# A change to a kernel

A Trainium2 kernel in Tile for eight cores. Each change is traced through the code before it is run; then its result is given, and at the end why.

## The inputs

From the reference program:

~~~python
kernel_name = 'mk_seq_postln_d1_jaxref_r8_7f47a7'
~~~

The reference program's inputs, by name, type and shape, before any split over the cores:

~~~text
L0_attn_x_BSE: bfloat16 [4, 1024, 128]
L0_attn_w_q: bfloat16 [128, 16, 64]
L0_attn_w_k: bfloat16 [128, 16, 64]
L0_attn_w_v: bfloat16 [128, 16, 64]
L0_attn_w_o: bfloat16 [128, 16, 64]
L0_ffn_W_exp: bfloat16 [128, 512]
L0_ffn_b_exp: bfloat16 [512]
L0_ffn_up_weights: bfloat16 [9, 256, 2, 2]
L0_ffn_up_bias: bfloat16 [512]
L0_ffn_down_weights: bfloat16 [9, 256, 2, 2]
L0_ffn_W_con: bfloat16 [512, 128]
L0_ffn_b_con: bfloat16 [128]
L0_ffn_down_bias: bfloat16 [128]
~~~

## The kernel

This version passes the check below.

~~~python
from contextlib import ExitStack
import concourse.bass as bass
from concourse import mybir
from concourse.libnrt import PhysicalAddress, get_dma_mask_from_physical, logical_to_physical_core_id
from concourse.masks import make_identity
BF = mybir.dt.bfloat16
F32 = mybir.dt.float32
I32 = mybir.dt.int32
ALU = mybir.AluOpType
ACT = mybir.ActivationFunctionType
AX = mybir.AxisListType
PSUM = bass.MemoryType.PSUM
EPS = 1e-5
EROOT = (0.03564453125, (128 * EPS) ** 0.5 - 0.03564453125)
RG = [list(range(8))]
def input_shard_spec():
    return {
        "L0_attn_x_BSE": (("core_a", "core_b"), None, None),
        "L0_attn_w_q": (None, "hbm", None),
        "L0_attn_w_k": (None, "hbm", None),
        "L0_attn_w_v": (None, "hbm", None),
        "L0_attn_w_o": (None, "hbm", None),
    }
def kernel(tc, ins, outs):
    nc = tc.nc
    out = outs[0]
    x = ins["L0_attn_x_BSE"]
    with ExitStack() as es:
        cst = es.enter_context(tc.tile_pool(name="cst", bufs=1))
        wrk = es.enter_context(tc.tile_pool(name="wrk", bufs=4))
        ptp = es.enter_context(tc.tile_pool(name="ptp", bufs=6))
        sps = es.enter_context(tc.tile_pool(name="sps", bufs=2, space=PSUM))
        ops = es.enter_context(tc.tile_pool(name="ops", bufs=2, space=PSUM))
        mps = es.enter_context(tc.tile_pool(name="mps", bufs=2, space=PSUM))
        def misc(name="misc", dt=F32):
            nmisc[0] += 1
            early = nmisc[0] <= 10 and nmisc[0] % 2 == 0
            return (ops if early else mps).tile([128, 512] if dt == F32 else [128, 1024], dt, name=name, tag="o" if early else "misc")
        nmisc = [0]
        ident = cst.tile([128, 128], BF, name="ident")
        make_identity(nc, ident[:])
        xk = cst.tile([128, 8, 128], BF, name="xk")
        wq = cst.tile([128, 512], BF, name="wq")
        wk = cst.tile([128, 512], BF, name="wk")
        wv = cst.tile([128, 512], BF, name="wv")
        wo = cst.tile([128, 512], BF, name="wo")
        def load_heads(eng, dst, key):
            eng.dma_start(out=dst[:], in_=ins[key][:, :, :].rearrange("e h k -> e (h k)"))
        nc.sync.dma_start(out=xk[:, 0:2, :], in_=x[0, 0:256, :].rearrange("(j p) d -> p j d", p=128))
        load_heads(nc.scalar, wk, "L0_attn_w_k")
        load_heads(nc.sync, wq, "L0_attn_w_q")
        load_heads(nc.scalar, wv, "L0_attn_w_v")
        nc.sync.dma_start(out=xk[:, 2:8, :], in_=x[0, 256:1024, :].rearrange("(j p) d -> p j d", p=128))
        load_heads(nc.sync, wo, "L0_attn_w_o")
        rank = nc.sync.partition_id()
        pid = nc.partition_id()
        par = pid % 2
        chunk = pid // 2
        other = chunk * 2 + (1 - par)
        nc.scalar.preload_act_table(ACT.Exp)
        wz = cst.tile([128, 128], BF, name="wz")
        nc.vector.memset(wz[:], 0.0)
        va = cst.tile([128, 8, 8, 65], BF, name="va")
        nc.gpsimd.memset(va[:, :, :, 64:65], 1.0)
        bw = [ins["L0_ffn_up_weights"], ins["L0_ffn_down_weights"]]
        wst = [cst.tile([128, 2, 2 ** s * 4], BF, name=f"wst{s}") for s in range(7)]
        for s in range(7):
            r = 2 ** s
            n = 64 // r
            for side in range(2):
                src = bw[side][s, bass.ds(chunk * 64, 64), :, :].rearrange("(n w) a b -> n (w a b)", w=r)
                nc.sync.dma_start(out=wst[s][:, side, :], in_=src.unsqueeze(1).to_broadcast([n, 2 * r, 4 * r]))
        w7 = cst.tile([128, 2, 2, 4], BF, name="w7")
        w8 = cst.tile([128, 2, 2, 4], BF, name="w8")
        for side in range(2):
            nc.sync.dma_start(out=w7[:, side, :, :], in_=bw[side][7, :, :, :].rearrange("(n p) a b -> p n (a b)", p=128))
            nc.sync.dma_start(out=w8[:, side, :, :], in_=bw[side][8, :, :, :].rearrange("(n p) a b -> p n (a b)", p=128))
        wexp = cst.tile([128, 128], BF, name="wexp")
        nc.sync.dma_start(out=wexp[:], in_=ins["L0_ffn_W_exp"][:, bass.ds(chunk * 128, 128)])
        wcon = cst.tile([128, 4, 128], BF, name="wcon")
        nc.sync.dma_start(out=wcon[:], in_=ins["L0_ffn_W_con"][:, :].rearrange("(c p) d -> p c d", p=128))
        bexp = cst.tile([128, 1], BF, name="bexp")
        upb = cst.tile([128, 4], BF, name="upb")
        brow = cst.tile([128, 129], BF, name="brow")
        nc.gpsimd.memset(brow[:], 0.0)
        nc.gpsimd.memset(brow[0:1, 128:129], EROOT[0])
        nc.gpsimd.memset(brow[32:33, 128:129], EROOT[1])
        with nc.allow_non_contiguous_dma(reason="small bias columns"):
            nc.sync.dma_start(out=bexp[:], in_=ins["L0_ffn_b_exp"][bass.ds(chunk * 128, 128)].rearrange("(p o) -> p o", o=1))
            nc.sync.dma_start(out=upb[:], in_=ins["L0_ffn_up_bias"][:].rearrange("(c p) -> p c", p=128))
        nc.sync.dma_start(out=brow[0:1, 0:128], in_=ins["L0_ffn_b_con"][:].rearrange("(o d) -> o d", o=1))
        nc.sync.dma_start(out=brow[1:2, 0:128], in_=ins["L0_ffn_down_bias"][:].rearrange("(o d) -> o d", o=1))
        cent = cst.tile([128, 128], BF, name="cent")
        nc.gpsimd.tensor_scalar(out=cent[:], in0=ident[:], scalar1=1.0, scalar2=-1.0 / 128, op0=ALU.mult, op1=ALU.add)
        hcent = cst.tile([128, 128], BF, name="hcent")
        nc.gpsimd.tensor_scalar(out=hcent[:], in0=ident[:], scalar1=0.5, scalar2=-1.0 / 256, op0=ALU.mult, op1=ALU.add)
        nhalf = cst.tile([128, 4], F32, name="nhalf")
        nc.gpsimd.memset(nhalf[:], -0.5)
        ones2 = cst.tile([128, 128], BF, name="ones2")
        nc.gpsimd.memset(ones2[:], 1.0)
        xT = cst.tile([128, 1024], BF, name="xT")
        qT = cst.tile([128, 4, 1024], BF, name="qT")
        kT = cst.tile([128, 4, 1024], BF, name="kT")
        def evac(eng, dst, src):
            if eng == "a":
                nc.scalar.copy(dst, src)
            else:
                nc.vector.tensor_copy(dst, src)
        def proj_x(t, eng):
            ps = misc("xtp", BF)
            for b in range(2):
                nc.tensor.transpose(ps[:, b * 128:(b + 1) * 128], xk[:, 2 * t + b, :], ident[:])
            evac(eng, xT[:, 256 * t:256 * t + 256], ps[:, 0:256])
        def proj_qk(t, w, dst, hp0, n, eng):
            ps = misc("qkp")
            for i in range(n):
                hp = hp0 + i
                nc.tensor.matmul(ps[:, i * 256:(i + 1) * 256], lhsT=w[:, hp * 128:(hp + 1) * 128], rhs=xT[:, 256 * t:256 * t + 256], start=True, stop=True)
            evac(eng, dst[:, hp0:hp0 + n, 256 * t:256 * t + 256], ps[:, 0:n * 256].rearrange("p (n q) -> p n q", n=n))
        def proj_v(j, eng):
            ps = misc("vp")
            nc.tensor.matmul(ps[:], lhsT=xT[:, j * 128:(j + 1) * 128], rhs=wv[:], start=True, stop=True)
            evac(eng, va[:, j, :, 0:64], ps[:].rearrange("p (h k) -> p h k", h=8))
        woT = cst.tile([128, 4, 128], BF, name="woT")
        def proj_wo():
            ps = misc("wop")
            for c in range(4):
                nc.tensor.matmul(ps[:, c * 128:(c + 1) * 128], lhsT=wo[:, c * 128:(c + 1) * 128], rhs=cent[:], start=True, stop=True)
            nc.vector.tensor_copy(woT[:].rearrange("p a b -> p (a b)"), ps[:])
        def projections(t):
            e = "v"
            return [
                lambda: proj_x(t, e),
                lambda: proj_qk(t, wq, qT, 0, 2, e),
                lambda: proj_qk(t, wk, kT, 0, 2, e),
                lambda: proj_v(2 * t, e),
                lambda: proj_v(2 * t + 1, e),
                lambda: proj_qk(t, wq, qT, 2, 2, e),
                lambda: proj_qk(t, wk, kT, 2, 2, e),
            ]
        class Unit:
            pass
        units = []
        for t in range(4):
            for hp in range(4):
                order = list(range(t))
                order.insert(0 if t == 1 and hp == 3 else min(t, 1), None)
                for k, jp in enumerate(order):
                    u = Unit()
                    u.t, u.hp, u.jp = t, hp, jp
                    u.diag = jp is None
                    u.first = k == 0
                    u.last = k == t
                    units.append(u)
        def s_mm(u):
            t, hp = u.t, u.hp
            ps = sps.tile([128, 2, 512], F32, name="s", tag="s")
            p = ptp.tile([128, 2, 512], BF, name="pt", tag="pt")
            def mm(dst, hh, j, q0, n):
                r0 = hh * 64
                nc.tensor.matmul(dst, lhsT=kT[r0:r0 + 64, hp, j * 128:(j + 1) * 128], rhs=qT[r0:r0 + 64, hp, q0:q0 + n], start=True, stop=True, skip_group_check=True)
            if u.diag:
                for hh in range(2):
                    mm(ps[:, hh, 0:256], hh, 2 * t, 256 * t, 256)
                for hh in range(2):
                    mm(ps[:, hh, 256:384], hh, 2 * t + 1, 256 * t + 128, 128)
                nc.scalar.activation(p[:, :, 0:384], ps[:, :, 0:384], ACT.Exp, scale=0.125)
                pm = p[:].rearrange("p h (b q) -> p h b q", q=128)[:, :, 0::2, :]
                nc.gpsimd.affine_select(out=pm, in_=pm, pattern=[[0, 2], [0, 2], [1, 128]], compare_op=ALU.is_ge, fill=0.0, base=0, channel_multiplier=-1)
            else:
                for b in range(2):
                    for hh in range(2):
                        mm(ps[:, hh, b * 256:(b + 1) * 256], hh, 2 * u.jp + b, 256 * t, 256)
                nc.scalar.activation(p[:], ps[:], ACT.Exp, scale=0.125)
            u.p = p
        rall = cst.tile([128, 4, 4, 2, 2], F32, name="rall")
        ot = [cst.tile([128, 4, 256], BF, name=f"ot{t}") for t in range(2)]
        obox = {}
        def av_mm(u):
            t, hp = u.t, u.hp
            if u.first:
                obox[(t, hp)] = ops.tile([128, 512], F32, name="o", tag="o")
            o = obox[(t, hp)][:, 0:260].rearrange("p (a b c) -> p a b c", a=2, b=2)
            blocks = []
            for hh in range(2):
                if u.diag:
                    blocks += [(0, hh, 2 * t, 0), (1, hh, 2 * t, 128), (1, hh, 2 * t + 1, 256)]
                else:
                    blocks += [(qt, hh, 2 * u.jp + b, b * 256 + qt * 128) for b in range(2) for qt in range(2)]
            for i, (qt, hh, j, c0) in enumerate(blocks):
                nc.tensor.matmul(o[:, qt, hh, :], lhsT=u.p[:, hh, c0:c0 + 128], rhs=va[:, j, 2 * hp + hh, :], start=(u.first and i == 0), stop=u.last, skip_group_check=True)
            if u.last:
                r = rall[:, t, hp, :, :]
                nc.vector.reciprocal(r, o[:, :, :, 64])
                on = wrk.tile([128, 2, 2, 64], BF, name="on", tag="on")
                nc.vector.tensor_tensor(out=on[:], in0=o[:, :, :, 0:64], in1=r.unsqueeze(3).to_broadcast([128, 2, 2, 64]), op=ALU.mult)
                u.on = on
        def o_transpose(*us):
            ps = misc("otp", BF)
            for i, u in enumerate(us):
                for qt in range(2):
                    nc.tensor.transpose(ps[:, i * 256 + qt * 128:i * 256 + (qt + 1) * 128], u.on[:, qt, :, :].rearrange("p h k -> p (h k)"), ident[:])
            t, hp, n = us[0].t, us[0].hp, len(us)
            nc.vector.tensor_copy(ot[t % 2][:, hp:hp + n, :].rearrange("p a b -> p (a b)"), ps[:, 0:n * 256])
        ysend = [cst.tile([128, 128], BF, name=f"ysend{t}") for t in range(4)]
        yrecv = [cst.tile([128, 8, 128], BF, name=f"yrecv{t}") for t in range(3)]
        ylast = cst.tile([128, 128], BF, name="ylast")
        fown = cst.tile([128, 2], BF, name="fown")
        nc.gpsimd.memset(fown[:], 0.0)
        flast = cst.tile([128, 8, 2], BF, name="flast")
        yown = [cst.tile([128, 128], F32, name=f"yown{t}") for t in range(4)]
        pre = [cst.tile([128, 129], F32, name=f"pre{t}") for t in range(4)]
        for t in range(4):
            nc.gpsimd.memset(pre[t][:, 128:129], (128 * EPS) ** 0.5)
        x1T = cst.tile([128, 512], BF, name="x1T")
        fsend = cst.tile([128, 512], BF, name="fsend")
        frecv = cst.tile([128, 8, 512], BF, name="frecv")
        fevery = cst.tile([128, 8, 512], BF, name="fevery")
        fcount = cst.tile([1, 1], I32, name="fcount")
        fm = cst.tile([128, 1], BF, name="fm")
        onec = cst.tile([128, 1], BF, name="onec")
        nc.gpsimd.memset(onec[:], 1.0)
        wsend = cst.tile([128, 260], BF, name="wsend")
        nc.gpsimd.memset(wsend[:], 0.0)
        wall = cst.tile([128, 8, 260], BF, name="wall")
        every = [cst.tile([128, 8, 128], BF, name=f"every{t}") for t in range(4)]
        for t in range(4):
            nc.vector.memset(every[t][:], 0.0)
        class Norm:
            def __init__(self, srcs):
                n = self.n = len(srcs)
                self.srcs = srcs
                self.st = wrk.tile([128, n, 6], F32, name="st", tag=f"st{n}")
                self.mv = wrk.tile([128, n, 2], F32, name="mv", tag=f"mv{n}")
                self.ve = wrk.tile([128, n], F32, name="ve", tag=f"ve{n}")
                self.rs = wrk.tile([128, n], F32, name="rs", tag=f"rs{n}")
            def stats(self, i):
                nc.vector.bn_stats(out=self.st[:, i, :], in_=self.srcs[i])
            def aggr(self, i):
                nc.vector.bn_aggr(out=self.mv[:, i, :], in_=self.st[:, i, :])
            def rstd(self):
                nc.vector.tensor_scalar_add(self.ve[:], self.mv[:, :, 1], EPS)
                nc.gpsimd.tensor_tensor(self.rs[:], self.ve[:], nhalf[:, 0:self.n], op=ALU.pow)
            def apply(self, i, dst):
                nc.vector.tensor_scalar(out=dst, in0=self.srcs[i], scalar1=self.mv[:, i, 0:1], scalar2=self.rs[:, i:i + 1], op0=ALU.subtract, op1=ALU.mult)
        class CNorm:
            def __init__(self, srcs):
                n = self.n = len(srcs)
                self.srcs = srcs
                self.sq = wrk.tile([128, n], F32, name="sq", tag=f"sq{n}")
                self.rs = wrk.tile([128, n], F32, name="rs", tag=f"rs{n}")
            def square(self, i, on_act):
                if on_act:
                    junk = wrk.tile([128, 129], BF, name="junk", tag="junka")
                    nc.scalar.activation(junk[:], self.srcs[i], ACT.Square, accum_out=self.sq[:, i:i + 1])
                else:
                    junk = wrk.tile([128, 129], BF, name="junk", tag="junkv")
                    nc.vector.scalar_tensor_tensor(out=junk[:], in0=self.srcs[i], scalar=1.0, in1=self.srcs[i], op0=ALU.mult, op1=ALU.mult, accum_out=self.sq[:, i:i + 1])
            def rstd(self):
                nc.gpsimd.tensor_tensor(self.rs[:], self.sq[:], nhalf[:, 0:self.n], op=ALU.pow)
            def apply(self, i, dst):
                nc.vector.tensor_scalar(out=dst, in0=self.srcs[i][:, 0:128], scalar1=self.rs[:, i:i + 1], scalar2=128 ** 0.5, op0=ALU.mult, op1=ALU.mult)
        def ln_stats(srcs):
            a = Norm(srcs)
            for i in range(a.n):
                a.stats(i)
            for i in range(a.n):
                a.aggr(i)
            a.rstd()
            return a
        def ln_apply(a, dsts):
            for i, d in enumerate(dsts):
                a.apply(i, d)
        with tc.collective(replica_groups=RG, shared_outs=[wall[:]] + [b[:] for b in yrecv[:3]] + [e[:] for e in every] + [frecv[:], fevery[:], ylast[:], flast[:]], sems=12) as cc:
            def bcast(dst, src, k):
                inc = cc.remote_dma_broadcast_einops(dst[:], src[:], remote_sem=cc.sems[k], repeat="R p f -> S p R f")
                cc.wait_inc(cc.sems[k], inc, acquire=[dst[:]])
            def route(arm, rank):
                phys = logical_to_physical_core_id(arm.logical - arm.logical % 8 + rank, arm.node_id_4)
                pa = PhysicalAddress.from_phys(phys, node_id=arm.node_id_4)
                return dict(pid=pa.pnc, routing_id=pa.rid, dma_engine_mask=get_dma_mask_from_physical(int(arm) % 128, phys))
            def arrivals(arm, ranks):
                me = int(arm) % 128
                base = arm.logical - arm.logical % 8
                return sum(get_dma_mask_from_physical(logical_to_physical_core_id(base + r, arm.node_id_4), me).bit_count() for r in ranks)
            def y_mm(y, t, hp):
                for qt in range(2):
                    yq = y[:, qt * 128:(qt + 1) * 128]
                    if hp is None:
                        lh = xT[:, 256 * t:256 * t + 256].rearrange("p (q two) -> p two q", two=2)[:, qt, :]
                        nc.tensor.matmul(yq, lhsT=lh, rhs=hcent[:], start=(qt == 0), stop=False, skip_group_check=True)
                    else:
                        lh = ot[t % 2][:, hp, :].rearrange("p (q two) -> p two q", two=2)[:, qt, :]
                        nc.tensor.matmul(yq, lhsT=lh, rhs=woT[:, hp, :], start=False, stop=(hp == 3), skip_group_check=True)
            def finish_t(t):
                y = misc("y")
                y_mm(y, t, None)
                for hp in range(4):
                    y_mm(y, t, hp)
                send_t(t, y)
                nc.vector.tensor_copy(yown[t][:], y[:, bass.ds(par * 128, 128)])
            def flags():
                rf = rall[:].rearrange("p t a b c -> p (t a b c)")
                g1 = wrk.tile([128, 64], F32, name="g1", tag="g1")
                g2 = wrk.tile([128, 64], F32, name="g2", tag="g2")
                nc.vector.tensor_scalar(out=g1[:], in0=rf, scalar1=1e-30, scalar2=None, op0=ALU.is_ge)
                nc.vector.scalar_tensor_tensor(out=g2[:], in0=rf, scalar=1e30, in1=g1[:], op0=ALU.is_le, op1=ALU.mult)
                nc.vector.tensor_reduce(out=fown[:, 0:1], in_=g2[:], axis=AX.X, op=ALU.min)
            def send_t(t, y):
                nc.vector.tensor_copy(ysend[t][:], y[:, bass.ds((1 - par) * 128, 128)])
                bcast(yrecv[t], ysend[t], t)
            def swap_last(y):
                nc.vector.tensor_copy(ysend[3][:], y[:, bass.ds((1 - par) * 128, 128)])
                nc.vector.tensor_copy(yown[3][:], y[:, bass.ds(par * 128, 128)])
                for arm in tc.SwitchCoreId([mybir.EngineType.Pool]):
                    peer = arm.logical % 8 ^ 1
                    cc.remote_dma(ylast[:], ysend[3][:], remote_sem=cc.sems[3], **route(arm, peer))
                    cc.wait_inc(cc.sems[3], arrivals(arm, [peer]), acquire=[ylast[:]])
                flags()
                bcast(flast, fown, 11)
            def recv_last():
                nc.vector.tensor_tensor(out=pre[3][:, 0:128], in0=yown[3][:], in1=ylast[:], op=ALU.add)
            def recv_t(t):
                nc.vector.tensor_tensor(out=pre[t][:, 0:128], in0=yown[t][:], in1=yrecv[t][:, bass.ds(other, 1), :].rearrange("p o d -> p (o d)"), op=ALU.add)
            def store(t, eng):
                ov = out[:, :, :].rearrange("b (t p two) d -> t p b (two d)", t=4, two=2)
                eng.dma_start(out=ov[t], in_=every[t][:].rearrange("p (b two) d -> p b (two d)", two=2))
            n1 = {}
            def norm1_stats():
                a = n1[0] = CNorm([pre[t][:] for t in range(3)])
                for t in range(3):
                    a.square(t, False)
                a.rstd()
            def count_flags():
                ps = misc("cnt")
                nc.tensor.matmul(ps[0:1, 0:1], lhsT=fm[:], rhs=onec[:], start=True, stop=True)
                nc.vector.tensor_copy(fcount[:], ps[0:1, 0:1])
            def exact_attention():
                qrow = cst.tile([128, 1], F32, name="qrow")
                krow = cst.tile([128, 1024], F32, name="krow")
                pen = cst.tile([128, 2, 1024], F32, name="pen")
                sf = cst.tile([128, 1024], F32, name="sf")
                pf = cst.tile([128, 1024], BF, name="pf")
                ptf = cst.tile([128, 8, 128], BF, name="ptf")
                qs = cst.tile([128, 256], BF, name="qs")
                ks = cst.tile([128, 1024], BF, name="ks")
                vs = cst.tile([128, 8, 2, 64], BF, name="vs")
                ws = cst.tile([128, 128], BF, name="ws")
                xs = cst.tile([128, 256], BF, name="xs")
                onf = cst.tile([128, 2, 64], BF, name="onf")
                otf = cst.tile([128, 128], BF, name="otf")
                yall = cst.tile([128, 4, 2, 128], F32, name="yall")
                sc = cst.tile([128, 4], F32, name="sc")
                ya = cst.tile([128, 4, 128], F32, name="ya")
                gf = cst.tile([128, 4, 512], BF, name="gf")
                gs = cst.tile([128, 5, 128], BF, name="gs")
                ofa = cst.tile([128, 512], BF, name="ofa")
                nc.gpsimd.iota(krow[:], pattern=[[1, 1024]], base=0, channel_multiplier=0, allow_small_or_imprecise_dtypes=True)
                nc.gpsimd.iota(qrow[:], pattern=[[0, 1]], base=0, channel_multiplier=2, allow_small_or_imprecise_dtypes=True)
                def rows(ap, qt):
                    return ap.rearrange("p (q two) -> p two q", two=2)[:, qt, :]
                for ti in range(4):
                    nc.vector.tensor_copy(xs[:], xT[:, bass.ds(ti * 256, 256)])
                    for qt in range(2):
                        y = misc("yf")
                        nc.tensor.matmul(y[:, 0:128], lhsT=rows(xs[:], qt), rhs=hcent[:], start=True, stop=True)
                        nc.vector.tensor_copy(yall[:, bass.ds(ti, 1), qt, :].rearrange("p o d -> p (o d)"), y[:, 0:128])
                        nc.vector.tensor_scalar(out=pen[:, qt, :], in0=krow[:], scalar1=qrow[:], scalar2=-3e38, op0=ALU.is_gt, op1=ALU.mult)
                        nc.vector.tensor_scalar(out=qrow[:], in0=qrow[:], scalar1=float(1 if qt == 0 else 255), scalar2=None, op0=ALU.add)
                    for hi in range(4):
                        nc.vector.tensor_copy(qs[:], qT[:, bass.ds(hi, 1), bass.ds(ti * 256, 256)].rearrange("p o q -> p (o q)"))
                        nc.vector.tensor_copy(ks[:], kT[:, bass.ds(hi, 1), :].rearrange("p o q -> p (o q)"))
                        nc.vector.tensor_copy(vs[:], va[:, :, bass.ds(hi * 2, 2), 0:64])
                        nc.vector.tensor_copy(ws[:], woT[:, bass.ds(hi, 1), :].rearrange("p o q -> p (o q)"))
                        for qt in range(2):
                            for hh in range(2):
                                r0 = hh * 64
                                ps = sps.tile([128, 2, 512], F32, name="s", tag="s")
                                for b in range(2):
                                    nc.tensor.matmul(ps[:, b, :], lhsT=rows(qs[r0:r0 + 64, :], qt), rhs=ks[r0:r0 + 64, b * 512:(b + 1) * 512], start=True, stop=True)
                                nc.vector.tensor_tensor(out=sf[:], in0=ps[:].rearrange("p a b -> p (a b)"), in1=pen[:, qt, :], op=ALU.add)
                                nc.vector.tensor_reduce(out=sc[:, 0:1], in_=sf[:], axis=AX.X, op=ALU.max)
                                nc.vector.tensor_scalar(out=sc[:, 1:2], in0=sc[:, 0:1], scalar1=-0.125, scalar2=None, op0=ALU.mult)
                                nc.scalar.activation(pf[:], sf[:], ACT.Exp, scale=0.125, bias=sc[:, 1:2], accum_out=sc[:, 2:3])
                                nc.vector.reciprocal(sc[:, 3:4], sc[:, 2:3])
                                pp = misc("ptp", BF)
                                for j in range(8):
                                    nc.tensor.transpose(pp[:, j * 128:(j + 1) * 128], pf[:, j * 128:(j + 1) * 128], ident[:])
                                nc.vector.tensor_copy(ptf[:].rearrange("p j q -> p (j q)"), pp[:])
                                po = misc("po")
                                for j in range(8):
                                    nc.tensor.matmul(po[:, 0:64], lhsT=ptf[:, j, :], rhs=vs[:, j, hh, :], start=(j == 0), stop=(j == 7))
                                nc.vector.tensor_scalar(out=onf[:, hh, :], in0=po[:, 0:64], scalar1=sc[:, 3:4], scalar2=None, op0=ALU.mult)
                            pt = misc("otf", BF)
                            nc.tensor.transpose(pt[:, 0:128], onf[:].rearrange("p h k -> p (h k)"), ident[:])
                            nc.vector.tensor_copy(otf[:], pt[:, 0:128])
                            y = misc("yf")
                            nc.tensor.matmul(y[:, 0:128], lhsT=otf[:], rhs=ws[:], start=True, stop=True)
                            yd = yall[:, bass.ds(ti, 1), qt, :].rearrange("p o d -> p (o d)")
                            nc.vector.tensor_tensor(out=yd, in0=y[:, 0:128], in1=yd, op=ALU.add)
                nc.vector.tensor_copy(fsend[:].rearrange("p (t d) -> p t d", t=4), yall[:, :, bass.ds(1 - par, 1), :].rearrange("p t o d -> p t (o d)"))
                bcast(frecv, fsend, 9)
                nc.vector.tensor_tensor(
                    out=ya[:],
                    in0=yall[:, :, bass.ds(par, 1), :].rearrange("p t o d -> p t (o d)"),
                    in1=frecv[:, bass.ds(other, 1), :].rearrange("p o (t d) -> p t (o d)", t=4),
                    op=ALU.add,
                )
                for ti in range(4):
                    src = ya[:, bass.ds(ti, 1), :].rearrange("p o d -> p (o d)")
                    x1b = wrk.tile([128, 128], BF, name="x1b", tag="x1b")
                    ln_apply(ln_stats([src]), [x1b[:]])
                    ps = misc("x1p", BF)
                    nc.tensor.transpose(ps[:, 0:128], x1b[:], ident[:])
                    nc.vector.tensor_copy(x1T[:, bass.ds(ti * 128, 128)], ps[:, 0:128])
                for b in range(4):
                    ps = misc("fup")
                    nc.tensor.matmul(ps[:], lhsT=wup[:, b * 128:(b + 1) * 128], rhs=x1T[:], start=True, stop=True)
                    nc.scalar.activation(gf[:, b, :], ps[:], ACT.Gelu, bias=bup[:, b:b + 1])
                for ti in range(4):
                    nc.vector.tensor_copy(gs[:, 0:4, :], gf[:, :, bass.ds(ti * 128, 128)])
                    nc.vector.tensor_copy(gs[:, 4, :], x1T[:, bass.ds(ti * 128, 128)])
                    z = misc("zf")[:, 0:128]
                    nc.tensor.matmul(z, lhsT=ones2[:], rhs=brow[:, 0:128], start=True, stop=False)
                    nc.tensor.matmul(z, lhsT=gs[:, 4, :], rhs=cent[:], start=False, stop=False)
                    for b in range(4):
                        nc.tensor.matmul(z, lhsT=gs[:, b, :], rhs=wall[:, 2 * b, 130:258], start=False, stop=(b == 3))
                    ln_apply(ln_stats([z]), [ofa[:, bass.ds(ti * 128, 128)]])
                bcast(fevery, ofa, 10)
                for t in range(4):
                    nc.vector.tensor_copy(every[t][:], fevery[:, :, t * 128:(t + 1) * 128])
                    store(t, nc.gpsimd)
            def norm1_apply(a):
                x1 = wrk.tile([128, a.n, 128], BF, name="x1b", tag=f"x1b{a.n}")
                for i in range(a.n):
                    a.apply(i, x1[:, i, :])
                a.x1 = x1
            def norm1_tr(a, t):
                ps = misc("x1p", BF)
                for i in range(a.n):
                    nc.tensor.transpose(ps[:, i * 128:(i + 1) * 128], a.x1[:, i, :], ident[:])
                nc.vector.tensor_copy(x1T[:, t * 128:(t + a.n) * 128], ps[:, 0:a.n * 128])
            kk = cst.tile([128, 2, 2, 2, 2, 2], F32, name="kk")
            prep = {}
            def ffn_prep_pool():
                eng = nc.gpsimd
                m1 = cst.tile([128, 7], F32, name="m1")
                m0 = cst.tile([128, 7], F32, name="m0")
                idx = cst.tile([128, 7], I32, name="idx")
                bit = cst.tile([128, 7], I32, name="bit")
                eng.iota(idx[:], pattern=[[0, 7]], base=0, channel_multiplier=1)
                for s in range(7):
                    eng.memset(bit[:, s:s + 1], 2 ** s)
                nc.vector.tensor_tensor(out=bit[:], in0=idx[:], in1=bit[:], op=ALU.bitwise_and)
                nc.vector.tensor_scalar(out=m1[:], in0=bit[:], scalar1=1, scalar2=None, op0=ALU.is_ge)
                nc.vector.tensor_scalar(out=m0[:], in0=bit[:], scalar1=1, scalar2=None, op0=ALU.is_lt)
                yield
                tcur = None
                for s in range(7):
                    r = 2 ** s
                    w4 = wst[s][:].rearrange("p a (w o i) -> p a o w i", o=2, i=2)
                    sel = cst.tile([128, 2, 2, r], F32, name=f"sel{s}")
                    sel1 = cst.tile([128, 2, 2, r], F32, name=f"selb{s}")
                    eng.tensor_tensor(sel[:], w4[:, :, :, :, 0], m0[:, s:s + 1].unsqueeze(2).unsqueeze(3).to_broadcast([128, 2, 2, r]), op=ALU.mult)
                    if s > 4:
                        yield
                    eng.tensor_tensor(sel1[:], w4[:, :, :, :, 1], m1[:, s:s + 1].unsqueeze(2).unsqueeze(3).to_broadcast([128, 2, 2, r]), op=ALU.mult)
                    if s > 2:
                        yield
                    eng.tensor_tensor(sel[:], sel[:], sel1[:], op=ALU.add)
                    if s > 5:
                        yield
                    if tcur is None:
                        tcur = sel[:].rearrange("p a o w -> p a (o w)")
                    else:
                        tn = cst.tile([128, 2, 2, r], BF if s == 6 else F32, name=f"tn{s}")
                        for o in range(2):
                            eng.tensor_tensor(tn[:, :, o, :], tcur, sel[:, :, o, :], op=ALU.mult)
                        tcur = tn[:].rearrange("p a o w -> p a (o w)")
                    yield
                prep["M"] = tcur
            wet = cst.tile([128, 129], BF, name="wet")
            kc = cst.tile([128, 4], F32, name="kc")
            xa = cst.tile([128, 128], F32, name="xa")
            xb = cst.tile([128, 128], BF, name="xb")
            xc = cst.tile([128, 128], F32, name="xc")
            mT = cst.tile([128, 128], BF, name="mT")
            wmean = cst.tile([128, 1], F32, name="wmean")
            bmean = cst.tile([128, 1], F32, name="bmean")
            def center_bias():
                nc.vector.tensor_reduce(out=bmean[:], in_=brow[:, 0:128], axis=AX.X, op=ALU.add)
                nc.vector.tensor_scalar(out=bmean[:], in0=bmean[:], scalar1=1.0 / 128, scalar2=None, op0=ALU.mult)
                nc.vector.tensor_scalar(out=brow[:, 0:128], in0=brow[:, 0:128], scalar1=bmean[:], scalar2=None, op0=ALU.subtract)
            def ffn_kk():
                for side in range(2):
                    for o8 in range(2):
                        a7 = w7[:, side, :, :].rearrange("p i8 (o7 i7) -> p o7 i8 i7", o7=2)
                        a8 = w8[:, side, :, o8 * 2:o8 * 2 + 2].unsqueeze(3).to_broadcast([128, 2, 2, 2])
                        nc.gpsimd.tensor_tensor(kk[:, side, o8, :, :, :], a7, a8, op=ALU.mult)
                kv = kk[:].rearrange("p a b c d e -> p a (b c) (d e)")
                nc.gpsimd.tensor_copy(kc[:].unsqueeze(2), kv[:, 1, :, bass.ds(chunk, 1)])
            def ffn_wet():
                ps = misc("wet", BF)
                nc.tensor.transpose(ps[:, 0:128], wexp[:], ident[:])
                nc.vector.tensor_copy(wet[:, 0:128], ps[:, 0:128])
                nc.vector.tensor_copy(wet[:, 128:129], bexp[:])
            def ffn_x(co):
                if co == 0:
                    nc.gpsimd.tensor_tensor(xa[:], wcon[:, 0, :], kc[:, 0:1].to_broadcast([128, 128]), op=ALU.mult)
                else:
                    dst = xb if co == 3 else xa
                    nc.gpsimd.tensor_tensor(xc[:], wcon[:, co, :], kc[:, co:co + 1].to_broadcast([128, 128]), op=ALU.mult)
                    nc.gpsimd.tensor_tensor(dst[:], xa[:], xc[:], op=ALU.add)
            def ffn_mT():
                ps = misc("mTp", BF)
                nc.tensor.transpose(ps[:, 0:128], prep["M"][:, 1, :], ident[:])
                nc.vector.tensor_copy(mT[:], ps[:, 0:128])
            def ffn_prep_send():
                ps = misc("yp")
                nc.tensor.matmul(ps[:, 0:129], lhsT=prep["M"][:, 0, :], rhs=wet[:], start=True, stop=True, skip_group_check=True)
                nc.tensor.matmul(ps[:, 130:258], lhsT=mT[:], rhs=xb[:], start=True, stop=True, skip_group_check=True)
                nc.vector.tensor_copy(wsend[:, 0:129], ps[:, 0:129])
                nc.vector.tensor_reduce(out=wmean[:], in_=ps[:, 130:258], axis=AX.X, op=ALU.add)
                nc.vector.tensor_scalar(out=wmean[:], in0=wmean[:], scalar1=1.0 / 128, scalar2=None, op0=ALU.mult)
                nc.vector.tensor_scalar(out=wsend[:, 130:258], in0=ps[:, 130:258], scalar1=wmean[:], scalar2=None, op0=ALU.subtract)
                bcast(wall, wsend, 4)
            wup = cst.tile([128, 512], BF, name="wup")
            bup = cst.tile([128, 4], F32, name="bup")
            bupb = cst.tile([128, 4], BF, name="bupb")
            dg = cst.tile([128, 16, 128], BF, name="dg")
            def ffn_prep_dg(co):
                kv = kk[:].rearrange("p a b c d e -> p a (b c) (d e)")
                for ci in range(4):
                    nc.vector.tensor_scalar(out=dg[:, co * 4 + ci, :], in0=ident[:], scalar1=kv[:, 0, co, ci:ci + 1], scalar2=None, op0=ALU.mult)
            def ffn_prep_all():
                kv = kk[:].rearrange("p a b c d e -> p a (b c) (d e)")
                wpair = wall[:].rearrange("p (c two) f -> p c two f", two=2)[:, :, 0, :]
                ps = misc("wupp")
                for co in range(4):
                    for ci in range(4):
                        nc.tensor.matmul(ps[:, co * 128:(co + 1) * 128], lhsT=wall[:, 2 * ci, 0:128], rhs=dg[:, co * 4 + ci, :], start=(ci == 0), stop=(ci == 3))
                nc.vector.tensor_copy(wup[:], ps[:])
                tb = cst.tile([128, 4, 4], F32, name="tb")
                nc.vector.tensor_tensor(out=tb[:], in0=kv[:, 0, :, :], in1=wpair[:, :, 128].unsqueeze(1).to_broadcast([128, 4, 4]), op=ALU.mult)
                tb2 = cst.tile([128, 4], F32, name="tb2")
                nc.vector.reduce_sum(out=tb2[:], in_=tb[:], axis=AX.X)
                nc.vector.tensor_tensor(out=bup[:], in0=tb2[:], in1=upb[:], op=ALU.add)
                nc.vector.tensor_copy(bupb[:], bup[:])
            def up_bias(b0, n, ps):
                w = bupb[:, b0:b0 + n].unsqueeze(2).to_broadcast([128, n, ps.shape[-1] // n])
                nc.tensor.matmul(ps, lhsT=ident[:], rhs=w, start=True, stop=False, skip_group_check=True)
            def up(b, ps, x1, first):
                nc.tensor.matmul(ps, lhsT=wup[:, b * 128:(b + 1) * 128], rhs=x1, start=first, stop=True, skip_group_check=True)
            def down(z, g, t):
                nc.tensor.matmul(z, lhsT=ones2[:], rhs=brow[:], start=True, stop=False, skip_group_check=True)
                z = z[:, 0:128]
                nc.tensor.matmul(z, lhsT=x1T[:, t * 128:(t + 1) * 128], rhs=cent[:], start=False, stop=False, skip_group_check=True)
                for b in range(4):
                    nc.tensor.matmul(z, lhsT=g[:, b * 128:(b + 1) * 128], rhs=wall[:, 2 * b, 130:258], start=False, stop=(b == 3), skip_group_check=True)
            def ship(ts):
                for arm in tc.SwitchCoreId([mybir.EngineType.Pool]):
                    r = arm.logical % 8
                    for t in ts:
                        if r:
                            cc.remote_dma(every[t][:, r, :], every[t][:, 0, :], remote_sem=cc.sems[5 + t], **route(arm, 0))
                        else:
                            cc.wait_inc(cc.sems[5 + t], arrivals(arm, range(1, 8)), acquire=[every[t][:, 1:8, :]])
            events = {}
            def later(step, *fs):
                events.setdefault(step, []).extend(fs)
            def warm(n):
                for _ in range(n):
                    nc.tensor.matmul(wps[:, 0, 0:128], lhsT=wz[:], rhs=wz[:], start=True, stop=True, skip_group_check=True)
            LAG = 3
            ENG = {mybir.EngineType.PE, mybir.EngineType.Activation, mybir.EngineType.DVE, mybir.EngineType.Pool}
            with tc.manual_schedule(engines=ENG):
                gen = ffn_prep_pool()
                done = []
                wps = sps.tile([128, 2, 512], F32, name="s", tag="s")
                A, V = "a", "v"
                warm(14)
                proj_x(0, V)
                warm(4)
                proj_qk(0, wk, kT, 0, 1, V)
                proj_qk(0, wq, qT, 0, 1, A)
                proj_qk(0, wq, qT, 1, 1, A)
                proj_qk(0, wk, kT, 1, 1, V)
                later(0, lambda: proj_qk(0, wq, qT, 2, 2, A), lambda: proj_qk(0, wk, kT, 2, 2, V))
                later(1, lambda: proj_x(1, V), lambda: proj_v(0, V))
                later(2, lambda: proj_v(1, A))
                later(3, lambda: proj_qk(1, wq, qT, 0, 2, A), lambda: proj_qk(1, wk, kT, 0, 2, V))
                later(4, lambda: proj_v(2, V))
                later(5, lambda: proj_v(3, A))
                later(6, lambda: proj_qk(1, wq, qT, 2, 2, V))
                later(7, lambda: proj_qk(1, wk, kT, 2, 2, A))
                later(8, lambda: proj_x(2, V))
                later(9, lambda: proj_qk(2, wq, qT, 0, 2, A))
                later(10, lambda: proj_qk(2, wk, kT, 0, 2, V))
                later(11, proj_wo)
                later(12, lambda: proj_v(4, A))
                later(13, lambda: proj_v(5, V))
                later(14, lambda: finish_t(0))
                later(15, lambda: proj_qk(2, wq, qT, 2, 2, V))
                later(16, lambda: proj_qk(2, wk, kT, 2, 2, V))
                later(19, lambda: proj_x(3, V))
                later(20, lambda: proj_qk(3, wq, qT, 0, 2, V))
                later(21, lambda: finish_t(1))
                later(22, lambda: proj_qk(3, wk, kT, 0, 2, V))
                later(24, lambda: proj_v(6, V))
                later(26, lambda: proj_v(7, V))
                later(28, lambda: proj_qk(3, wq, qT, 2, 2, V))
                later(29, lambda: proj_qk(3, wk, kT, 2, 2, V))
                later(30, lambda: finish_t(2))
                later(34, lambda: [recv_t(t) for t in range(3)], norm1_stats)
                later(36, lambda: norm1_apply(n1[0]))
                later(39, lambda: norm1_tr(n1[0], 0))
                for k in range(24):
                    later(k, lambda: next(gen, None))
                later(16, ffn_kk)
                later(23, ffn_wet)
                for co in range(4):
                    later(19 + co, lambda co=co: ffn_x(co))
                later(25, ffn_mT)
                later(27, ffn_prep_send)
                for co in range(4):
                    later(30 + co, lambda co=co: ffn_prep_dg(co))
                later(33, center_bias)
                later(34, ffn_prep_all)
                for i in range(len(units)):
                    s_mm(units[i])
                    if i >= LAG:
                        av_mm(units[i - LAG])
                    for f in events.pop(i, []):
                        f()
                    if i >= LAG + 2 and units[i - LAG - 2].last:
                        done.append(units[i - LAG - 2])
                        if done[-1].t == 3 or len(done) == 2:
                            o_transpose(*done)
                            done.clear()
                assert not events, sorted(events)
                gt = [cst.tile([128, 512], BF, name=f"gt{t}") for t in range(4)]
                n = len(units)
                def up_t(t, ps):
                    for b in range(4):
                        up(b, ps[:, b * 128:(b + 1) * 128], x1T[:, t * 128:(t + 1) * 128], False)
                def gelu(g, ps):
                    nc.scalar.activation(g, ps, ACT.Gelu)
                av_mm(units[n - 3])
                o_transpose(units[n - 5])
                av_mm(units[n - 2])
                nc.scalar.preload_act_table(ACT.Gelu)
                y = misc("y")
                y_mm(y, 3, None)
                for hp in range(2):
                    y_mm(y, 3, hp)
                s1 = sps.tile([128, 2, 512], F32, name="s", tag="s")
                av_mm(units[n - 1])
                s2 = sps.tile([128, 2, 512], F32, name="s", tag="s")
                y_mm(y, 3, 2)
                up_bias(0, 4, s1[:, 0, :])
                up_t(0, s1[:, 0, :])
                gelu(gt[0][:], s1[:, 0, :])
                o_transpose(units[n - 1])
                up_bias(0, 4, s2[:, 0, :])
                y_mm(y, 3, 3)
                swap_last(y)
                up_t(1, s2[:, 0, :])
                gelu(gt[1][:], s2[:, 0, :])
                up_bias(0, 4, s1[:, 1, :])
                up_t(2, s1[:, 1, :])
                gelu(gt[2][:], s1[:, 1, :])
                zs = []
                for t in range(2):
                    zs.append(ops.tile([128, 512], F32, name="z", tag="o")[:, 0:129])
                    down(zs[t], gt[t], t)
                zs.append(misc("z")[:, 0:129])
                down(zs[2], gt[2], 2)
                a2 = CNorm(zs[0:2])
                a2.square(0, True)
                a2.square(1, True)
                a22 = CNorm(zs[2:3])
                a22.square(0, True)
                recv_last()
                a1 = CNorm([pre[3][:]])
                a1.square(0, False)
                a1.rstd()
                a2.rstd()
                a22.rstd()
                s3 = sps.tile([128, 2, 512], F32, name="s", tag="s")
                for h in range(2):
                    up_bias(2 * h, 2, s3[:, h, 0:256])
                wps = sps.tile([128, 2, 512], F32, name="s", tag="s")
                warm(10)
                norm1_apply(a1)
                norm1_tr(a1, 3)
                for b in range(4):
                    up(b, s3[:, b // 2, b % 2 * 128:(b % 2 + 1) * 128], x1T[:, 384:512], False)
                for h in range(2):
                    gelu(gt[3][:, h * 256:(h + 1) * 256], s3[:, h, 0:256])
                for t in range(2):
                    a2.apply(t, every[t][:, 0, :])
                a22.apply(0, every[2][:, 0, :])
                ship(range(3))
                nc.vector.tensor_reduce(out=fm[:], in_=flast[:, :, 0], axis=AX.X, op=ALU.min)
                z3 = ops.tile([128, 512], F32, name="z", tag="o")
                down(z3[:, 0:129], gt[3], 3)
                count_flags()
                a3 = CNorm([z3[:, 0:129]])
                a3.square(0, True)
                a3.rstd()
                a3.apply(0, every[3][:, 0, :])
                ship([3])
            with tc.If(rank == 0):
                for t in range(4):
                    store(t, nc.sync)
            okv = nc.values_load(fcount[0:1, 0:1], engines=ENG, min_val=0, max_val=128)
            with tc.If(okv < 128, preferred_fallthrough_block=False):
                exact_attention()
~~~

## The check

Each version is built for the chip and then run in the instruction-level simulator with its race detector on. The run must end, and the outputs must be finite and agree with the reference within bounds. A version can fail by a data race, a semaphore race, a deadlock, NaN or inf, wrong values, a read of memory that it has not written, or a refusal by the build. The simulator fills memory that was never written with NaN and refuses most reads of bytes that still belong to an earlier tile. Tile gives a tile its slot at its first write; tiles of one tag take their slots in the order in which the code first writes them, while other ready work may be reordered; a deadlock over slots is found when the kernel is built.

## Change 1, to the kernel above

~~~diff
--- before.py
+++ after.py
@@ -195,13 +195,11 @@
                 on = wrk.tile([128, 2, 2, 64], BF, name="on", tag="on")
                 nc.vector.tensor_tensor(out=on[:], in0=o[:, :, :, 0:64], in1=r.unsqueeze(3).to_broadcast([128, 2, 2, 64]), op=ALU.mult)
                 u.on = on
-        def o_transpose(*us):
-            ps = misc("otp", BF)
-            for i, u in enumerate(us):
-                for qt in range(2):
-                    nc.tensor.transpose(ps[:, i * 256 + qt * 128:i * 256 + (qt + 1) * 128], u.on[:, qt, :, :].rearrange("p h k -> p (h k)"), ident[:])
-            t, hp, n = us[0].t, us[0].hp, len(us)
-            nc.vector.tensor_copy(ot[t % 2][:, hp:hp + n, :].rearrange("p a b -> p (a b)"), ps[:, 0:n * 256])
+        def o_transpose(u):
+            ps = obox[(u.t, u.hp)][:, 260:388].bitcast(BF)
+            for qt in range(2):
+                nc.tensor.transpose(ps[:, qt * 128:(qt + 1) * 128], u.on[:, qt, :, :].rearrange("p h k -> p (h k)"), ident[:])
+            nc.vector.tensor_copy(ot[u.t % 2][:, u.hp, :], ps)
         ysend = [cst.tile([128, 128], BF, name=f"ysend{t}") for t in range(4)]
         yrecv = [cst.tile([128, 8, 128], BF, name=f"yrecv{t}") for t in range(3)]
         ylast = cst.tile([128, 128], BF, name="ylast")
@@ -575,7 +573,6 @@
             ENG = {mybir.EngineType.PE, mybir.EngineType.Activation, mybir.EngineType.DVE, mybir.EngineType.Pool}
             with tc.manual_schedule(engines=ENG):
                 gen = ffn_prep_pool()
-                done = []
                 wps = sps.tile([128, 2, 512], F32, name="s", tag="s")
                 A, V = "a", "v"
                 warm(14)
@@ -633,10 +630,7 @@
                     for f in events.pop(i, []):
                         f()
                     if i >= LAG + 2 and units[i - LAG - 2].last:
-                        done.append(units[i - LAG - 2])
-                        if done[-1].t == 3 or len(done) == 2:
-                            o_transpose(*done)
-                            done.clear()
+                        o_transpose(units[i - LAG - 2])
                 assert not events, sorted(events)
                 gt = [cst.tile([128, 512], BF, name=f"gt{t}") for t in range(4)]
                 n = len(units)
~~~

### Trace

1. The diff, hunk by hunk.
 - Hunk 1: `o_transpose` takes one unit. Its PSUM target moves from `misc("otp", BF)` (pool `mps`, tag "misc") to `obox[(u.t, u.hp)][:, 260:388].bitcast(BF)`, inside the attention output tile (pool `ops`, tag "o", `bufs=2`). The copy writes `ot[u.t % 2][:, u.hp, :]`.
 - Hunk 2: the list `done` goes.
 - Hunk 3: the loop calls `o_transpose(units[i - LAG - 2])` for each last unit, with no pairing.

2. Shapes of the new view. Columns 260:388 are 128 fp32 words, bytes 1040 to 1552 of a 2048-byte tile. As bf16 that is 256 elements, and the two transposes fill 0:128 and 128:256. The copy reads `[128, 256]` into `ot[...][:, hp, :]`, also `[128, 256]`. Each transpose has unit step and an even count, and starts at byte 1040 or 1296, both multiples of 4. The Trainium skill's PSUM page says a 2-byte transpose writes 4-byte word pairs, so every element lands at its own place. The view is legal.

3. Does a transpose spoil the accumulators in columns 0:260 of the same bank? By the same page a 2-byte transpose clears the bank's written bits but leaves other data alone. The transpose reads `u.on`, which `nc.vector.tensor_tensor(out=on[:], in0=o[:, :, :, 0:64], ...)` makes after the group's last matmul. No later matmul adds to that group, and `nc.vector.reciprocal(r, o[:, :, :, 64])` precedes it on VectorE. The dependency through `on` orders the VectorE reads before the PE writes. That closes it.

4. Does the misc counter shift the early slots? `early = nmisc[0] <= 10 and nmisc[0] % 2 == 0`. Calls 1 to 5 are the opening `proj_x` and four `proj_qk`; step 0 makes 6 and 7, step 1 makes 8 and 9, step 2 makes 10. The first `o_transpose` runs at i = 5, later than all of these. The early "o" tiles are 2, 4, 6, 8 and 10, each evacuated by a copy written directly after its matmuls. No shift.

5. Unit indices. For t = 0, `order = []`, and `order.insert(0, None)` gives one entry, so `u.first = k == 0` and `u.last = k == t` are both true. Units 0 to 3 are each first and last. t = 1 gives units 4 to 11 (two per head pair), t = 2 gives 12 to 23, t = 3 gives 24 to 39.

6. Lifetime of an "o" tile. Before the change its last access was the `tensor_tensor` inside `av_mm`. Now it is the `tensor_copy` at the end of `o_transpose`, two loop trips later. Is a third tile of the tag first written before that?
 - i = 3: `av_mm(units[0])` first writes tile A, after early tile 10 has gone.
 - i = 4: `av_mm(units[1])` first writes tile B. Both slots of `bufs=2` are held.
 - i = 5: the order in the loop is `s_mm(units[5])`, then `av_mm(units[2])`, then the events, then `o_transpose(units[0])` since `i >= LAG + 2`.
 `av_mm(units[2])` has `u.first` true, so it makes tile C, and its first matmul needs a free slot of tag "o". Tile A is freed only after the two transposes and the copy of `o_transpose(units[0])`, written after that matmul. Tile B is freed only after `o_transpose(units[1])`, at i = 6.

7. Can the transposes of unit 0 go ahead of tile C's matmuls? Their data, `on` of unit 0, is ready and does not depend on tile C, so a free scheduler could hoist them. The loop is inside `with tc.manual_schedule(engines=ENG)`, and `ENG` names PE and DVE. The body of that context is not printed; its name and the hand-placed warm-ups and `later` steps indicate that the written order is kept on these engines. Then PE stands at C's first matmul, which waits for A's release, which waits for PE transposes behind it. This is a cycle with no other way out: no third slot, and no second queue for the transposes. The failure is at a slot allocation, so the builder finds it.

8. Later trips. For t = 1, the tile of units 4 and 5 is first written at i = 7 and transposed at i = 10; the tile two further is first written at i = 11, so it fits. The t = 0 to t = 1 seam has the same crowding: unit 3 is written at i = 6 and transposed at i = 8, while unit 4 wants a slot at i = 7, when units 2 (transposed at i = 7, after `av_mm`) and 3 hold both. For t = 2 and 3 the spacing is three and four trips, which is enough.

9. Tail. The loop ends at i = 39 with unit 34. `o_transpose(units[n - 5])` is unit 35, the last of hp = 2, and `units[n - 1]` is unit 39. Both calls pass one unit. The z tiles of tag "o" come after both. No fault there.

10. Consumers of `ot`. `finish_t(0)` at step 14 reads `ot[0]`; unit 3 is transposed at i = 8. `finish_t(1)` at 21 follows unit 11's transpose at i = 16. `ot[0]` is rewritten for t = 2 from i = 19 (unit 14), after step 14. Values would be right if the kernel could run.

11. Weighing. Shapes, alignment, written bits and `ot` order all hold. The slot cycle at i = 5 is met with every written-order schedule: two "o" slots are held by units 0 and 1, and unit 2's first matmul precedes the transpose that would free one. The forecast is a deadlock over slots found at build. The remaining doubt is whether `manual_schedule` would move the transposes ahead.

Verdict before the run: it deadlocks (chance of passing: 5 in 100).

### Result

The version deadlocked.

~~~text
concourse.bass_interp.DeadlockException: Deadlock detected!
Tile o_429 (needed by I-430, InstMatmult from kernel.py::191) is waiting for a slot of tag 'o' (without tag= or offset=, a tile's tag is its name) of pool 'ops' (bufs=2); all of that tag's slots are held by o_371, o_404.
If the tiles on a line above must be live at the same time, raise bufs= for their tag or give some of them another tag.
Core 0, ins I-431, InstMatmult from kernel.py::191 deadlocked waiting for instruction I-430, InstMatmult from kernel.py::191 to start in instruction I-431
Core 0, ins I-432, InstMatmult from kernel.py::191 deadlocked waiting for instruction I-431, InstMatmult from kernel.py::191 to start in instruction I-432
Core 0, ins I-435, InstMatmult from kernel.py::191 deadlocked waiting for instruction I-433, InstMatmult from kernels/tile_own_3
~~~

## Trying a fix

Step 6 found this fault, and step 8 its repeat at unit 4. The waiting `o_429` is tile C, whose first matmul is I-430; `o_371` and `o_404` are tiles A and B. The repair must write each due transpose before the next `av_mm`. The last printed line is cut.

~~~diff
--- before.py
+++ after.py
@@ -626,10 +626,10 @@
                 for i in range(len(units)):
                     s_mm(units[i])
+                    if i >= LAG + 2 and units[i - LAG - 2].last:
+                        o_transpose(units[i - LAG - 2])
                     if i >= LAG:
                         av_mm(units[i - LAG])
                     for f in events.pop(i, []):
                         f()
-                    if i >= LAG + 2 and units[i - LAG - 2].last:
-                        o_transpose(units[i - LAG - 2])
                 assert not events, sorted(events)
                 gt = [cst.tile([128, 512], BF, name=f"gt{t}") for t in range(4)]
~~~

At i = 5, 6 and 7 the transposes and copies of units 0, 1 and 2 now precede the first matmuls of units 2, 3 and 4. Later tiles have at least one trip to spare. The count of PSUM banks stays the same, and every `finish_t` still follows its transposes. The remaining risk is a second fault that the deadlock hid, above all the bf16 transpose inside an fp32 accumulator bank; the written bits argue against it. Chance of passing: 86 in 100.

The patched version passed the check.

The run confirms that the slots clear in the new order and that the values pass; it was not made on a chip. The patch cures the fault. It gives up having `av_mm` and the events of a trip ahead of the transposes on PE. The try's "must write each due transpose before the next `av_mm`" is too strong: only units 0, 1 and 2 needed it, and their transposes could instead target `misc` again.

## Why change 1 failed

The rule comes from the code and the message: tag "o" of pool `ops` has `bufs=2`, and a tile keeps its slot until its last access, so a third first write has to come after the last access of one of the two tiles that hold the slots. Before the change the `tensor_tensor` in `av_mm` was that last access. The transposes had tiles of their own from `misc("otp", BF)`, so the order of `av_mm` and `o_transpose` in a trip held no "o" slot.

On a chip. The build stops while the instructions are being ordered, so no program exists and nothing reaches a chip.

The trace in hindsight. The forecast was right. Step 6 decided it: three first writes at i = 3, 4 and 5 against two slots, with `av_mm` ahead of `o_transpose` in the trip. The recount of steps 2, 4 and 8 agrees: bytes 1040 to 1552, early calls ending at 10, unit 5 transposed at i = 10 and unit 8 opened at i = 11.

Step 7 rested on the unprinted body of `manual_schedule`; the result settles that the transposes were not moved ahead. The second crowding named in step 8, at i = 7 with units 2 and 3 holding both slots, is gone in the patched version, where unit 2's transposes come before `av_mm(units[4])`. Steps 3 and 10, on written bits and `ot` order, were not run in the failing version; the patched version uses the same view for every t and passed.

To carry over. When a change gives a pooled tile a later last access, count in the written order how many tiles of that tag are first written before it, and compare with `bufs`. A first write beyond `bufs` only waits where the last access can still run; it deadlocks where that access stands behind it, as the transposes do here on PE in the written order. Take the stretch where new tiles open fastest, here t = 0.
